# A change to a kernel

A Trainium2 kernel in raw Bass for eight cores. Each change is traced through the code before it is run; then its result is given, and at the end why.

## The inputs

From the reference program:

~~~python
kernel_name = 'mk_recurrent_d1_jaxref_2048_92a1a1'
def setup_inputs(seed: int = 0):
    np.random.seed(seed)
    _w = jnp.asarray
    def _L0_attn_setup():
        import jax, jax.numpy as jnp
        import numpy as np
        import math
        D_MODEL = 2048
        NUM_HEAD = 16
        HEAD_DIM = D_MODEL // NUM_HEAD
        def _trunc_normal(key, shape, std):
            return jax.random.truncated_normal(key, -3.0, 3.0, shape, dtype=jnp.float32) * std
        key = jax.random.key(seed)
        kx, kp, ko = jax.random.split(key, 3)
        b, s = (4, 2048)
        x = jax.random.normal(kx, (b, s, D_MODEL), dtype=jnp.float32)
        sigma_p = math.sqrt(2.0 / (D_MODEL + 3 * D_MODEL))
        w_project = _trunc_normal(kp, (3 * D_MODEL, D_MODEL), sigma_p)
        sigma_o = math.sqrt(2.0 / (D_MODEL + D_MODEL))
        w_out = _trunc_normal(ko, (D_MODEL, D_MODEL), sigma_o)
        return {'x': x, 'w_project': w_project, 'w_out': w_out}
    _L0_attn_in = _L0_attn_setup()
    def _L0_ffn_setup():
        import jax, jax.numpy as jnp
        import numpy as np
        ZERO_POINT = 128.0
        def _dequant(wq, scale):
            return (wq.astype(jnp.float32) - ZERO_POINT) * scale[:, None]
        key = jax.random.key(seed)
        ks = jax.random.split(key, 7)
        H, I = (2048, 8192)
        B, S = (2, 2048)
        hidden_state = jax.random.normal(ks[0], (B, S, H), dtype=jnp.float32)
        gate_w = jax.random.randint(ks[1], (I, H), 0, 256, dtype=jnp.int32)
        up_w = jax.random.randint(ks[2], (I, H), 0, 256, dtype=jnp.int32)
        down_w = jax.random.randint(ks[3], (H, I), 0, 256, dtype=jnp.int32)
        gate_scale = jax.random.uniform(ks[4], (I,), dtype=jnp.float32) * 0.02
        up_scale = jax.random.uniform(ks[5], (I,), dtype=jnp.float32) * 0.02
        down_scale = jax.random.uniform(ks[6], (H,), dtype=jnp.float32) * 0.02
        return {'hidden_state': hidden_state, 'gate_w': gate_w, 'gate_scale': gate_scale, 'up_w': up_w, 'up_scale': up_scale, 'down_w': down_w, 'down_scale': down_scale}
    _L0_ffn_in = _L0_ffn_setup()
    _d = {
        "L0_attn_x": _L0_attn_in["x"],
        "L0_attn_w_project": _L0_attn_in["w_project"],
        "L0_attn_w_out": _L0_attn_in["w_out"],
        "L0_ffn_gate_w": _L0_ffn_in["gate_w"],
        "L0_ffn_gate_scale": _L0_ffn_in["gate_scale"],
        "L0_ffn_up_w": _L0_ffn_in["up_w"],
        "L0_ffn_up_scale": _L0_ffn_in["up_scale"],
        "L0_ffn_down_w": _L0_ffn_in["down_w"],
        "L0_ffn_down_scale": _L0_ffn_in["down_scale"],
    }
    _x0 = _d["L0_attn_x"]
    _d["L0_attn_x"] = jax.random.normal(jax.random.fold_in(jax.random.key(seed), 1), (16, 2048, 2048), dtype=_x0.dtype)
    del _x0
    return _d
~~~

## The kernel

This version passes the check below. Parts that the changes do not touch are left out, as marked.

~~~python
import numpy as np
import ml_dtypes
from contextlib import ExitStack
import concourse.bass as bass
import concourse.mybir as mybir
from concourse.bass_utils import run_bass_kernel_spmd
F32 = mybir.dt.float32
BF16 = mybir.dt.bfloat16
I32 = mybir.dt.int32
AF = mybir.ActivationFunctionType
ALU = mybir.AluOpType
AX = mybir.AxisListType
bfloat16 = ml_dtypes.bfloat16
D = 2048
S = 2048
NH = 16
IFF = 8192
NCORE = 8
NSEQ = 2
DC = D // 128
ICN = IFF // 128
NT = S // 128
NG = NSEQ * NH
# ... lines 24 to 32 stand in the diff
KQ_SLOTS = (5, 7, 8, 10, 11, 12, 14, 15)
V_SLOTS = (0, 1, 2, 3, 4, 6, 9, 13)
LN_SLOTS = sorted([16 * gi for gi in range(1, 14)] + [16 * gi + 7 for gi in (11, 12, 13)])
def acc_uses_of_prologue():
    return [("K", 0, 0), ("Q", 0, 0)] + [("V", 0, tt) for tt in range(OPEN - 1)]
# ... lines 38 to 46 left out
def ln_slot(g):
    for k, first in enumerate(LN_SLOTS):
        if first <= g < first + 6:
            return NT + k, g - first
    return None, None
def acc_uses_of_slot(g):
    out = []
    if g < NSLOT:
# ... lines 55 to 61 left out
        elif gi + 1 < NG:
            if i in KQ_SLOTS:
                j = KQ_SLOTS.index(i)
                out.append(("KQ"[j % 2], gi + 1, j // 2))
            elif pair < NG // 2:
                out.append(("V", pair, (gi % 2) * 8 + V_SLOTS.index(i)))
# ... lines 68 to 70 left out
def pt_uses_of_slot(g):
# ... lines 72 to 74 left out
    u, at = ln_slot(g)
    if at in (4, 5):
        out.append(("L", u, at - 4))
# ... lines 78 to 81 left out
    ACC[use] = len(ACC)
PTU = {}
for use in [("L", tt, half) for tt in range(OPEN) for half in range(2)] + [
# ... lines 85 to 90 stand in the diff
    nc = bass.Bass("TRN2", target_bir_lowering=False, dynamic_dma_scratch_size=2048)
    x_in = nc.dram_tensor("x", [NSEQ, S, D], F32, kind="ExternalInput")
    xT_in = nc.dram_tensor("xT", [NSEQ, D, S], F32, kind="ExternalInput")
    wqk_in = nc.dram_tensor("wqk", [NH, 2, 128, D], F32, kind="ExternalInput")
    wv_in = nc.dram_tensor("wv", [NH // 2, 128, 2 * D], F32, kind="ExternalInput")
    wo_in = nc.dram_tensor("wo", [DC, 128, D], F32, kind="ExternalInput")
    wg_in = nc.dram_tensor("wg", [ICN, 128, D], I32, kind="ExternalInput")
    wu_in = nc.dram_tensor("wu", [ICN, 128, D], I32, kind="ExternalInput")
    wd_in = nc.dram_tensor("wd", [DC, 4, 128, D], I32, kind="ExternalInput")
    gs_in = nc.dram_tensor("gs", [128, ICN], F32, kind="ExternalInput")
    us_in = nc.dram_tensor("us", [128, ICN], F32, kind="ExternalInput")
    ds_in = nc.dram_tensor("ds", [128, DC], F32, kind="ExternalInput")
    mask_in = nc.dram_tensor("mask", [128, 128], BF16, kind="ExternalInput")
    ident_in = nc.dram_tensor("ident", [128, 128], BF16, kind="ExternalInput")
# ... lines 105 to 110 stand in the diff
    gs_sb = sb("gs_sb", [128, ICN], F32, c0)
    us_sb = sb("us_sb", [128, ICN], F32, c0 + 256)
    ds_sb = sb("ds_sb", [128, DC], F32, c0 + 512)
    mask_sb = sb("mask_sb", [128, 128], BF16, c0 + 576)
    ident_sb = sb("ident_sb", [128, 128], BF16, c0 + 832)
    c1 = c0 + 1088
    bnst = [sb(f"bnst{p}", [128, 24], F32, c1 + 96 * p) for p in range(2)]
    c2 = c1 + 192
    mv = [sb(f"mv{p}", [128, 2], F32, c2 + 32 * p) for p in range(2)]
    lnv = [sb(f"lnv{p}", [128, 1], F32, c2 + 64 + 32 * p) for p in range(2)]
    rstd = [sb(f"rstd{p}", [128, 1], F32, c2 + 128 + 32 * p) for p in range(2)]
    nmx = [sb(f"nmx{p}", [128, 1], F32, c2 + 192 + 32 * p) for p in range(2)]
    zs = [sb(f"zs{p}", [128, 1], F32, c2 + 256 + 32 * p) for p in range(2)]
    rz = [sb(f"rz{p}", [128, 1], F32, c2 + 320 + 32 * p) for p in range(2)]
    eps_sb = sb("eps_sb", [128, 1], F32, c2 + 384)
    X = c2 + 416
    xnT = sb("xnT", [128, NT, DC, 128], BF16, X)
    act_x = sb("act_x", [128, CH // 128, DC, 128], BF16, X)
    act_ao = sb("act_ao", [128, NH, CH], BF16, X)
    raw_i = [sb(f"raw_i{k}", [128, D], I32, X + 32768 + 8192 * k) for k in range(RAW)]
    raw_f = [sb(f"raw_f{k}", [128, D], F32, X + 32768 + 8192 * k) for k in range(RAW)]
    H = X + 65536
    h_all = sb("h_all", [128, ICN, CH], BF16, H)
    q_sb = [sb(f"q_sb{k}", [128, S], BF16, H + 4096 * k) for k in range(2)]
    k_sb = [sb(f"k_sb{k}", [128, S], BF16, H + 8192 + 4096 * k) for k in range(2)]
    v_sb = [sb(f"v_sb{k}", [128, NT, 256], BF16, at) for k, at in enumerate(
        (H + 16384, H + 24576, H + 131072 + 12288))]
    wqk_sb = [sb(f"wqk_sb{k}", [128, 2, DC, 128], BF16, H + 32768 + 8192 * k) for k in range(2)]
    wv_sb = [sb(f"wv_sb{k}", [128, DC, 256], BF16, H + 49152 + 8192 * k) for k in range(2)]
    B2 = H + 65536
    p_sb = [sb(f"p_sb{k}", [128, S], F32, B2 + 8192 * k) for k in range(2)]
    pn_sb = [sb(f"pn_sb{k}", [128, S], BF16, B2 + 16384 + 4096 * k) for k in range(2)]
    pT = [sb("pT_even", [128, 12, 512], BF16, B2 + 24576), sb("pT_odd", [128, 16, 512], BF16, B2 + 36864)]
    ao_st = [sb(f"ao_st{k}", [128, 512], BF16, B2 + 53248 + 1024 * k) for k in range(2)]
    F2 = H + 131072
# ... lines 146 to 159 stand in the diff
            return es.enter_context(nc.semaphore(name))
        ps = es.enter_context(nc.psum_tensor("ps", [128, 4096], F32))
        def s_psum(i, lo, hi):
            base = (i % 2) * 1024 if i < 8 else 0
            return ps[:, base + lo:base + hi]
        def pt_psum(r):
            b = 4 + r % 2
            return ps[:, b * 512:(b + 1) * 512].bitcast(BF16)
        def acc_psum(r, lo, hi):
            b = 6 + r % 2
            return ps[:, b * 512 + lo:b * 512 + hi]
        ident_ld, mask_ld, scale_ld = sem("ident_ld"), sem("mask_ld"), sem("scale_ld")
        xa_in = [sem(f"xa_in{k}") for k in range(3)]
        xb_in = sem("xb_in")
        xnd_out = sem("xnd_out")
        xnT_in = [sem(f"xnT_in{k}") for k in range(4)]
        wqk_in_done = [sem(f"wqk_ld{k}") for k in range(2)]
# ... lines 177 to 183 stand in the diff
        act_lnv, act_rstd, act_exp = sem("act_lnv"), sem("act_rstd"), sem("act_exp")
        act_pt, act_acc, act_silu = sem("act_pt"), sem("act_acc"), sem("act_silu")
        dve_eps, dve_bn, dve_mv, dve_xn = sem("dve_eps"), sem("dve_bn"), sem("dve_mv"), sem("dve_xn")
        dve_max, dve_rz, dve_pn, dve_pt = sem("dve_max"), sem("dve_rz"), sem("dve_pn"), sem("dve_pt")
# ... lines 188 to 204 stand in the diff
            eng.dma_start(out=xa0[1][:], in_=x_in[0][128:256, :]).then_inc(xa_in[1], 16)
            eng.dma_start(out=mask_sb[:], in_=mask_in.ap()).then_inc(mask_ld, 16)
            for tt in range(2, NT):
                if tt >= 3:
                    eng.wait_ge(dve_xn, tt - 2)
                eng.dma_start(out=xa0[tt % 3][:], in_=x_in[0][tt * 128:(tt + 1) * 128, :]).then_inc(xa_in[tt % 3], 16)
            eng.dma_start(out=gs_sb[:], in_=gs_in.ap()).then_inc(scale_ld, 16)
            eng.dma_start(out=us_sb[:], in_=us_in.ap()).then_inc(scale_ld, 16)
            eng.dma_start(out=ds_sb[:], in_=ds_in.ap()).then_inc(scale_ld, 16)
            for tt in range(NT):
# ... lines 215 to 259 stand in the diff
            def load_wqk(gi):
                if gi >= 2:
                    eng.wait_ge(pe_acc, ACC[("Q", gi - 2, 3)] + 1)
# ... lines 263 to 270 left out
            def store_xn(u):
                half0, half1 = PTU[("L", u, 0)], PTU[("L", u, 1)]
                for r in (half0, half1):
                    eng.wait_ge((act_pt, dve_pt)[r % 2], r // 2 + 1)
# ... lines 275 to 280 stand in the diff
                store_xn(u)
            load_wqk(1)
            load_wv(1)
            for g in range(NSLOT + 2):
# ... lines 285 to 289 left out
                for kind, b, _ in acc_uses_of_slot(g):
                    if kind == "AV":
                        eng.wait_ge(act_acc, ACC[("AV", b, 0)] + 1)
                        s, h, qg = b // 64, (b // 4) % NH, b % 4
                        eng.dma_start(out=aod[s, :, h, qg * 512:(qg + 1) * 512], in_=ao_st[b % 2][:]
                                      ).then_inc(ao_out[b % 2], 16)
                for kind, u, half in pt_uses_of_slot(g):
                    if kind == "L" and half == 1:
# ... lines 298 to 303 stand in the diff
                eng.dma_start(out=yT_out[q // 2, ot * 128:(ot + 1) * 128, (q % 2) * CH:(q % 2 + 1) * CH],
                              in_=xt_sb[n % 2][:]).then_inc(y_out[n % 2], 16)
        def vector_prog(eng):
# ... lines 307 to 314 left out
            def normalise(u, xt, xn):
                p = u % 2
                eng.wait_ge(act_rstd, u + 1)
                eng.tensor_scalar(xn[:], xt[:], mv[p][:, 0:1], rstd[p][:], ALU.subtract, ALU.mult).then_inc(dve_xn, 1)
            def evacuate_pt(use):
                kind, a, b = use
# ... lines 321 to 324 left out
                if kind == "P":
# ... lines 326 to 330 left out
                    dst = pT[blk % 2][:, 8 * b:8 * b + n, (i % 4) * 128:(i % 4 + 1) * 128]
                    eng.tensor_copy(dst, pt_psum(r)[:, 0:n * 128].rearrange("p (k t) -> p k t", t=128)
                                    ).then_inc(dve_pt, 1)
                else:
                    if a >= NT + 1:
                        eng.wait_ge(xnd_out, 16 * a)
# ... lines 337 to 350 stand in the diff
                bn_half(tt, xa0[tt % 3], 0)
                bn_half(tt, xa0[tt % 3], 1)
                bn_final(tt)
            def normalise_tile(tt):
                if tt >= 2:
                    eng.wait_ge(pe_pt, PTU[("L", tt - 2, 1)] + 1)
                normalise(tt, xa0[tt % 3], xn0[tt % 2])
            bn_tile(0)
            for tt in range(OPEN):
                bn_tile(tt + 1)
                normalise_tile(tt)
                if tt:
                    evacuate_pt(("L", tt - 1, 1))
            evacuate_pt(("L", OPEN - 1, 1))
            for g in range(NSLOT + 2):
                i = g % NT
                if g < NSLOT:
                    w = (i + 1) * 128
                    eng.wait_ge(pe_s, g + 1)
                    eng.reduce_max(nmx[g % 2][:], s_psum(i, 0, w), axis=AX.X, negate=True).then_inc(dve_max, 1)
                if 1 <= g <= NSLOT:
# ... lines 372 to 378 left out
                    eng.tensor_scalar(pn_sb[a % 2][:, 0:w], p_sb[a % 2][:, 0:w], rz[a % 2][:], None,
                                      ALU.mult, ALU.bypass).then_inc(dve_pn, 1)
                u, at = ln_slot(g)
                if at == 0:
                    eng.wait_ge(xb_in, 16 * (u - NT + 1))
                    bn_half(u, xa1, 0)
                if at == 1:
                    bn_half(u, xa1, 1)
                    bn_final(u)
                if at == 3:
# ... lines 389 to 398 left out
                if g == NSLOT - 12:
                    convert(0)
                if g == NSLOT - 9:
                    convert(1)
                if g == NSLOT - 6:
                    convert(2)
# ... lines 405 to 433 stand in the diff
                eng.wait_ge(dve_mv, u + 1)
                eng.activation(lnv[p][:], mv[p][:, 1:2], AF.Ln, bias=eps_sb[:]).then_inc(act_lnv, 1)
                eng.wait_ge(act_lnv, u + 1)
                eng.activation(rstd[p][:], lnv[p][:], AF.Exp, scale=-0.5).then_inc(act_rstd, 1)
            def evacuate_pt(use):
                kind, a, b = use
# ... lines 440 to 443 left out
                if kind == "P":
# ... lines 445 to 449 left out
                    dst = pT[blk % 2][:, 8 * b:8 * b + n, (i % 4) * 128:(i % 4 + 1) * 128]
                    eng.activation(dst, pt_psum(r)[:, 0:n * 128].rearrange("p (k t) -> p k t", t=128),
                                   AF.Copy).then_inc(act_pt, 1)
                else:
                    if a >= NT + 1:
                        eng.wait_ge(xnd_out, 16 * a)
                    dst = xnT[:, a, 8 * b:8 * b + 8, :] if a < NT else xs1[:, 8 * b:8 * b + 8, :]
                    eng.activation(dst, pt_psum(r).rearrange("p (k t) -> p k t", t=128), AF.Copy).then_inc(act_pt, 1)
            def evacuate_acc(use):
                kind, a, b = use
                r = ACC[use]
                eng.wait_ge(pe_acc, r + 1)
                if kind == "V":
                    if a >= 3:
                        eng.wait_ge(pe_acc, ACC[("AV", (2 * a - 5) * 4 + 3, 0)] + 1)
                    eng.activation(v_sb[a % 3][:, b, :], acc_psum(r, 0, 256), AF.Copy).then_inc(act_acc, 1)
                elif kind == "K":
                    eng.activation(k_sb[a % 2][:, b * 512:(b + 1) * 512], acc_psum(r, 0, 512), AF.Copy
                                   ).then_inc(act_acc, 1)
                elif kind == "Q":
                    eng.activation(q_sb[a % 2][:, b * 512:(b + 1) * 512], acc_psum(r, 0, 512), AF.Copy,
                                   scale=SM_SCALE).then_inc(act_acc, 1)
                else:
                    if a >= 2:
                        eng.wait_ge(ao_out[a % 2], 16 * (a // 2))
                    eng.activation(ao_st[a % 2][:], acc_psum(r, 0, 512), AF.Copy).then_inc(act_acc, 1)
            eng.wait_ge(dve_eps, 1)
            inv_std(0)
            for tt in range(OPEN):
                inv_std(tt + 1)
                evacuate_pt(("L", tt, 0))
            for use in acc_uses_of_prologue():
                evacuate_acc(use)
            for g in range(NSLOT + 2):
# ... lines 484 to 495 left out
                u, at = ln_slot(g)
                if at == 2:
                    inv_std(u)
                for use in pt_uses_of_opening(g):
                    evacuate_pt(use)
                for use in acc_uses_of_opening(g):
                    evacuate_acc(use)
# ... lines 503 to 526 stand in the diff
                if r >= 2:
                    eng.wait_ge((act_pt, dve_pt)[r % 2], r // 2)
                for k in range(n):
                    mm = eng.transpose(pt_psum(r)[:, k * 128:(k + 1) * 128],
                                       src[:, (first + k) * 128:(first + k + 1) * 128], ident_sb[:])
                mm.then_inc(pe_pt, 1)
# ... lines 533 to 535 left out
            def project(use):
                kind, a, b = use
                r = ACC[use]
                acc_free(r)
                s = (2 * a if kind == "V" else a) // NH
                if s == 0:
                    last = ("L", b if kind == "V" else 4 * b + 3, 1)
# ... lines 543 to 546 left out
                else:
                    eng.wait_ge(xnT_in[b // 4 if kind == "V" else b], 64)
                if kind == "V":
                    eng.wait_ge(wv_in_done[a % 2], 16 * (a // 2 + 1))
                    for dc in range(DC):
                        mm = eng.matmul(acc_psum(r, 0, 256), xnT[:, b, dc, :], wv_sb[a % 2][:, dc, :],
                                        start=(dc == 0), stop=(dc == DC - 1))
                else:
                    eng.wait_ge(wqk_in_done[a % 2], 32 * (a // 2 + 1))
                    for dc in range(DC):
                        mm = eng.matmul(acc_psum(r, 0, 512).rearrange("p (a t) -> p a t", t=128),
                                        wqk_sb[a % 2][:, "QK".index(kind), dc, :], xnT[:, 4 * b:4 * b + 4, dc, :],
                                        start=(dc == 0), stop=(dc == DC - 1))
                mm.then_inc(pe_acc, 1)
            def weighted_sum(blk):
# ... lines 562 to 573 left out
                for kb in range(4 * qg + 4):
                    lo = max(0, kb - 4 * qg) * 128
                    mm = eng.matmul(acc_psum(r, lo, 512), v[:, kb, off:off + 128], pT[blk % 2][:, kb, lo:512],
                                    start=(kb == 0), stop=(kb == 4 * qg + 3))
                mm.then_inc(pe_acc, 1)
# ... lines 579 to 593 left out
            def turn_tile(tt):
                eng.wait_ge(dve_xn, tt + 1)
                transposes(("L", tt, 0), xn0[tt % 2], 0, 8)
                transposes(("L", tt, 1), xn0[tt % 2], 8, 8)
            for tt in range(OPEN):
                turn_tile(tt)
            for use in acc_uses_of_prologue():
                project(use)
            for g in range(NSLOT + 2):
                if g < NSLOT:
                    scores(g)
                for use in pt_uses_of_slot(g):
                    kind, a, b = use
                    if kind == "P":
# ... lines 608 to 620 left out
                    project(use)
            eng.wait_ge(act_exp, NSLOT)
            eng.wait_ge(act_acc, len(ACC))
# ... lines 624 to 638 stand in the diff
                            eng.wait_ge(dve_wb, u + 1)
                            for dc in range(DC):
# ... lines 641 to 664 stand in the diff
                            for c in range(16):
# ... lines 666 to 672 stand in the diff
        with nc.Block() as block:
            @block.sync
            def _(eng):
# ... lines 676 to 689 left out
def kernel(L0_attn_x, L0_attn_w_project, L0_attn_w_out, L0_ffn_gate_w,
# ... lines 691 to 699 left out
    wg = np.asarray(L0_ffn_gate_w, dtype=np.int32).reshape(ICN, 128, DC, 128)
    wg = np.ascontiguousarray(wg.transpose(0, 3, 2, 1).reshape(ICN, 128, D))
    wu = np.asarray(L0_ffn_up_w, dtype=np.int32).reshape(ICN, 128, DC, 128)
    wu = np.ascontiguousarray(wu.transpose(0, 3, 2, 1).reshape(ICN, 128, D))
    wd = np.asarray(L0_ffn_down_w, dtype=np.int32).reshape(DC, 128, 4, 16, 128)
    wd = np.ascontiguousarray(wd.transpose(0, 2, 4, 3, 1).reshape(DC, 4, 128, D))
    gs = np.ascontiguousarray(np.asarray(L0_ffn_gate_scale, dtype=np.float32).reshape(ICN, 128).T)
# ... lines 707 to 718 left out
~~~

## The check

Each version is built for the chip and then run in the instruction-level simulator with its race detector on. The run must end, and the outputs must be finite and agree with the reference within bounds. A version can fail by a data race, a semaphore race, a deadlock, NaN or inf, wrong values, a read of memory that it has not written, or a refusal by the build. The simulator fills memory that was never written with NaN and refuses most reads of bytes that still belong to an earlier tile.

## Change 1, to the kernel above

~~~diff
--- before.py
+++ after.py
@@ -24,9 +24,23 @@
 NSLOT = NG * NT
 CH = 1024
 NCH = NSEQ * S // CH
-UNITS = 2 * ICN + 5 * DC
+GU = 2 * ICN
+DOWN = 5 * DC
+STEPS = ICN + DC
 RAW = 3
 WB = 4
+WB0 = 6
+NM = 7
+CWS = 8
+FAST = ICN
+CW_CHUNK = FAST * NM
+AX_OF = (4, 5, 6, 1, 0, 2, 3)
+UNIT_OF = [(0, w) for w in range(GU + DOWN)] + [(q, GU + w) for q in range(1, NCH) for w in range(DOWN)]
+BASE = [UNIT_OF.index((q, GU)) for q in range(NCH)]
+XC_ITEMS = [(q, j, mi) for q in range(1, NCH) for j in range(4) for mi in range(NM)]
+XC_SLOT = {}
+for n, item in enumerate(XC_ITEMS):
+    XC_SLOT[(32, 256, 288)[n // 28] + n % 28] = item
 SM_SCALE = 1.0 / float(np.sqrt(128))
 LN_EPS = 1e-5
 OPEN = 4
@@ -85,6 +99,19 @@
         u for g in range(NSLOT + 2) for u in pt_uses_of_slot(g) + pt_uses_of_opening(g)]:
     PTU[use] = len(PTU)
 LAST_PROJECTION = max(ACC[("V", NG // 2 - 1, 15)], ACC[("Q", NG - 1, 3)])
+def set_count(q, step):
+    if q == 0:
+        return step + 1
+    return STEPS + (q - 1) * DC + step - FAST + 1
+def silu_count(q, step):
+    return step + 1 if q == 0 else STEPS + (q - 1) * DC + step - FAST + 1
+def wb_slot(u):
+    q, w = UNIT_OF[u]
+    return w % WB0 if w < GU else (w - GU) % WB
+def xc_counts(q):
+    items = [it for it in XC_ITEMS if it[0] <= q]
+    plain = sum(it[2] in (3, 5) for it in items)
+    return len(items) - plain, plain
 def pt_evacs(r):
     return (r + 2) // 2, (r + 1) // 2
 def build_nc():
@@ -105,6 +132,8 @@
     yT_out = nc.dram_tensor("yT", [NSEQ, D, S], F32, kind="ExternalOutput")
     xnd = nc.dram_tensor("xnd", [NSEQ, NT, 128, D], BF16, kind="Internal")
     aod = nc.dram_tensor("aod", [NSEQ, 128, NH, S], BF16, kind="Internal")
+    cwd = nc.dram_tensor("cwd", [FAST // 2, 2, NM, 128, 1024], BF16, kind="Internal")
+    xcd = nc.dram_tensor("xcd", [NCH - 1, NM, 128, 4, 1024], BF16, kind="Internal")
     def sb(name, shape, dtype, off):
         return nc.alloc_sbuf_tensor_at(name, shape, dtype, offset=off)
     c0 = 3072
@@ -146,14 +175,24 @@
     xa0 = [sb(f"xa0_{k}", [128, D], F32, at) for k, at in enumerate((F2, F2 + 12288, B2 + 36864 + 8192))]
     xn0 = [sb(f"xn0_{k}", [128, D], BF16, at) for k, at in enumerate((F2 + 8192, B2 + 55296))]
     silu_sb = sb("silu_sb", [128, CH], BF16, F2)
-    g_sb = sb("g_sb", [128, CH], F32, F2 + 2048)
-    xt_sb = [sb(f"xt_sb{k}", [128, CH], F32, F2 + 6144 + 4096 * k) for k in range(2)]
-    wb = [sb(f"wb{k}", [128, DC, 128], BF16, (X + 57344 + 4096 * k) if k < 2 else (F2 + 14336 + 4096 * (k - 2)))
-          for k in range(WB)]
+    sg_sb = sb("sg_sb", [128, 2, CH], BF16, F2)
+    wb_at = [X + 57344, X + 61440, F2 + 4096, F2 + 8192, F2 + 12288, F2 + 16384]
+    wb = [sb(f"wb{k}", [128, DC, 128], BF16, at) for k, at in enumerate(wb_at)]
+    cw = [sb(f"cw{k}", [128, 8, 128], BF16, wb_at[k // 2] + 2048 * (k % 2)) for k in range(CWS)]
+    ax = [sb(f"ax{k}", [128, 4, 8, 128], BF16, X + 8192 * k) for k in range(NM)]
+    g_sb = sb("g_sb", [128, CH], F32, F2 + 12288)
+    xt_sb = [sb(f"xt_sb{k}", [128, CH], F32, F2 + 16384 + 4096 * k) for k in range(2)]
+    cst = [sb(f"cst{k}", [128, 8, 128], BF16, F2 + 20480 + 2048 * k) for k in range(2)]
+    w_sb = sb("w_sb", [128, 512], F32, F2 + 12288)
+    w2_sb = sb("w2_sb", [128, 512], F32, F2 + 14336)
+    s1_sb = sb("s1_sb", [128, 512], F32, F2 + 16384)
+    s3_sb = sb("s3_sb", [128, 512], F32, F2 + 18432)
+    s4_sb = sb("s4_sb", [128, 512], F32, F2 + 24576)
+    xst = [sb(f"xst{k}", [128, 8, 128], BF16, B2 + 59392 + 2048 * k) for k in range(2)]
     xa1 = sb("xa1", [128, D], F32, F2)
     xn1 = sb("xn1", [128, D], BF16, F2 + 8192)
     xs1 = sb("xs1", [128, DC, 128], BF16, B2 + 55296)
-    assert B2 + 55296 + 4096 <= F2 and F2 + 22528 <= 229344, F2 + 22528
+    assert B2 + 63488 <= F2 and F2 + 26624 <= 229344, F2 + 26624
     es = ExitStack()
     with es:
         def sem(name):
@@ -177,7 +216,15 @@
         wv_in_done = [sem(f"wv_ld{k}") for k in range(2)]
         ao_out = [sem(f"ao_out{k}") for k in range(2)]
         raw_in = [sem(f"raw_in{k}") for k in range(RAW)]
-        act_in = sem("act_in")
+        act_in, ao_in = sem("act_in"), sem("ao_in")
+        ax_in = [sem(f"ax_in{k}") for k in range(NM)]
+        cw_in = [sem(f"cw_in{k}") for k in range(CWS)]
+        xst_out = [sem(f"xst_out{k}") for k in range(2)]
+        cst_out = [sem(f"cst_out{k}") for k in range(2)]
+        xplain_out, cplain_out = sem("xplain_out"), sem("cplain_out")
+        pool_x, pool_w = sem("pool_x"), sem("pool_w")
+        pe_cw, act_s, act_sq = sem("pe_cw"), sem("act_s"), sem("act_sq")
+        dve_w, dve_c, dve_h = sem("dve_w"), sem("dve_c"), sem("dve_h")
         xt_in = [sem(f"xt_in{k}") for k in range(2)]
         y_out = [sem(f"y_out{k}") for k in range(2)]
         pe_s, pe_pt, pe_acc, pe_unit = sem("pe_s"), sem("pe_pt"), sem("pe_acc"), sem("pe_unit")
@@ -188,17 +235,25 @@
         dve_wb, dve_set, dve_y = sem("dve_wb"), sem("dve_set"), sem("dve_y")
         def unit_of_step(q, step):
             if step < ICN:
-                return q * UNITS + 2 * step, 2
-            return q * UNITS + 2 * ICN + 5 * (step - ICN), 5
+                return 2 * step
+            return BASE[q] + 5 * (step - ICN)
         def unit_source(u):
-            w = u % UNITS
-            if w < 2 * ICN:
+            w = UNIT_OF[u][1]
+            if w < GU:
                 return (wg_in, wu_in)[w % 2][w // 2], False
-            ot, part = (w - 2 * ICN) // 5, (w - 2 * ICN) % 5
+            ot, part = (w - GU) // 5, (w - GU) % 5
             order = (4, 0, 1, 2, 3) if ot == DC - 1 else (0, 1, 2, 3, 4)
             if order[part] == 4:
                 return wo_in[ot], True
             return wd_in[ot, order[part]], False
+        def product(f, mi):
+            b = (NM * f + mi) % 8
+            return ps[:, b * 512:(b + 1) * 512]
+        def quad_read(eng, f, k):
+            if f % 2:
+                eng.wait_ge(act_sq, 4 * (f // 2) + k)
+            elif f:
+                eng.wait_ge(dve_h, 4 * (f // 2 - 1) + k)
         def sync_prog(eng):
             eng.dma_start(out=ident_sb[:], in_=ident_in.ap()).then_inc(ident_ld, 16)
             eng.dma_start(out=xa0[0][:], in_=x_in[0][0:128, :]).then_inc(xa_in[0], 16)
@@ -215,45 +270,86 @@
                 eng.wait_ge(dve_xn, NT + tt)
                 eng.dma_start(out=xa1[:], in_=x_in[1][tt * 128:(tt + 1) * 128, :]).then_inc(xb_in, 16)
             eng.wait_ge(xnd_out, 16 * 2 * NT)
+            eng.wait_ge(pool_x, xc_counts(1)[0])
+            eng.wait_ge(xplain_out, 16 * xc_counts(1)[1])
             for tt in range(NT):
                 if tt % 4 == 0:
                     eng.wait_ge(pe_acc, ACC[("Q", NH - 1, tt // 4)] + 1)
                 eng.dma_start(out=xnT[:, tt], in_=xnd[1, tt].rearrange("p (c t) -> p c t", c=DC)
                               ).then_inc(xnT_in[tt // 4], 16)
             eng.wait_ge(pe_acc, LAST_PROJECTION + 1)
-            def load_act_x(q):
-                for tt in range(CH // 128):
-                    eng.dma_start(out=act_x[:, tt],
-                                  in_=xnd[q // 2, (q % 2) * 8 + tt].rearrange("p (c t) -> p c t", c=DC)
-                                  ).then_inc(act_in, 16)
             def load_xt(n):
                 q, ot = n // DC, n % DC
                 if n >= 2:
                     eng.wait_ge(y_out[n % 2], 16 * (n // 2))
+                if ot < 2 and q:
+                    eng.wait_ge(dve_h, 4 * (FAST // 2) * q)
+                if n < 2:
+                    eng.wait_ge(pool_w, 10 * (ICN // 2))
+                    eng.wait_ge(cplain_out, 16 * 4 * (ICN // 2))
+                    for k in range(2):
+                        eng.wait_ge(cst_out[k], 16 * 5 * (ICN // 2))
                 eng.dma_start(out=xt_sb[n % 2][:],
                               in_=xT_in[q // 2, ot * 128:(ot + 1) * 128, (q % 2) * CH:(q % 2 + 1) * CH]
                               ).then_inc(xt_in[n % 2], 16)
-            load_act_x(0)
-            for u in range(NCH * UNITS):
-                q, w = u // UNITS, u % UNITS
-                if w == 2 * ICN + 7:
-                    eng.wait_ge(pe_unit, q * UNITS + 2 * ICN)
+            def load_ao(q):
+                if q == 0:
+                    eng.wait_ge(pe_unit, GU)
                     for k in range(2):
                         eng.wait_ge(ao_out[k], 16 * 2 * NG)
-                    for k in range(8):
-                        eng.dma_start(out=act_ao[:, 2 * k:2 * k + 2, :],
-                                      in_=aod[q // 2, :, 2 * k:2 * k + 2, (q % 2) * CH:(q % 2 + 1) * CH]
-                                      ).then_inc(act_in, 16)
-                if w >= 2 * ICN and (w - 2 * ICN) % 5 == 2:
-                    load_xt(q * DC + (w - 2 * ICN) // 5)
-                if q and w == 2:
-                    eng.wait_ge(pe_unit, q * UNITS - 4)
-                    load_act_x(q)
+                else:
+                    eng.wait_ge(pe_cw, CW_CHUNK * q)
+                for k in range(8):
+                    eng.dma_start(out=act_ao[:, 2 * k:2 * k + 2, :],
+                                  in_=aod[q // 2, :, 2 * k:2 * k + 2, (q % 2) * CH:(q % 2 + 1) * CH]
+                                  ).then_inc(ao_in, 16)
+            def load_unit(u):
+                q, w = UNIT_OF[u]
                 if u >= RAW:
                     eng.wait_ge(dve_wb, u - RAW + 1)
+                if q and w < GU + RAW:
+                    eng.wait_ge(pe_cw, CW_CHUNK * q - 4)
                 src, is_float = unit_source(u)
                 dst = (raw_f if is_float else raw_i)[u % RAW]
                 eng.dma_start(out=dst[:], in_=src).then_inc(raw_in[u % RAW], 16)
+            def load_down(q):
+                for v in range(DOWN):
+                    if v == 7:
+                        load_ao(q)
+                    if v % 5 == 3:
+                        load_xt(q * DC + v // 5)
+                    load_unit(BASE[q] + v)
+            def load_fast(q):
+                end = BASE[q - 1] + DOWN
+                for mi in range(NM):
+                    a = AX_OF[mi]
+                    if a >= 4:
+                        eng.wait_ge(dve_wb, max(u for u in range(end - RAW, end) if u % RAW == a - 4) + 1)
+                    else:
+                        eng.wait_ge(pe_unit, end - 4)
+                    eng.dma_start(out=ax[a][:].rearrange("p t c j -> p (t c j)"),
+                                  in_=xcd[q - 1, mi].rearrange("p t f -> p (t f)")).then_inc(ax_in[a], 16)
+                for k in range(CW_CHUNK):
+                    c = (q - 1) * CW_CHUNK + k
+                    if k < CWS:
+                        eng.wait_ge(pe_unit, end - WB + k // 2 + 1)
+                    else:
+                        eng.wait_ge(pe_cw, c - CWS + 1)
+                    eng.dma_start(out=cw[k % CWS][:].rearrange("p c j -> p (c j)"),
+                                  in_=cwd[k // (2 * NM), k // NM % 2, k % NM]).then_inc(cw_in[k % CWS], 16)
+            eng.wait_ge(pool_x, xc_counts(NCH - 1)[0])
+            eng.wait_ge(xplain_out, 16 * xc_counts(NCH - 1)[1])
+            for tt in range(CH // 128):
+                eng.dma_start(out=act_x[:, tt], in_=xnd[0, tt].rearrange("p (c t) -> p c t", c=DC)
+                              ).then_inc(act_in, 16)
+            for u in range(GU):
+                load_unit(u)
+            load_down(0)
+            for k in range(2):
+                eng.wait_ge(xst_out[k], 16 * xc_counts(NCH - 1)[0] // 2)
+            for q in range(1, NCH):
+                load_fast(q)
+                load_down(q)
             for k in range(2):
                 eng.wait_ge(y_out[k], 16 * NCH * DC // 2)
         def gpsimd_prog(eng):
@@ -275,6 +371,44 @@
                 src = xnT[:, u] if u < NT else xs1[:]
                 eng.dma_start(out=xnd[u // NT, u % NT].rearrange("p (c t) -> p c t", c=DC), in_=src
                               ).then_inc(xnd_out, 16)
+            def combine_x(q, j, mi):
+                n = XC_ITEMS.index((q, j, mi))
+                if q == 2 and j == 0 and mi == 0:
+                    for k in range(4):
+                        eng.wait_ge(xnT_in[k], 64)
+                first = (q % 2) * 8 + j
+                lo0, hi0 = xnT[:, first, 0:8, :], xnT[:, first, 8:16, :]
+                lo1, hi1 = xnT[:, first + 4, 0:8, :], xnT[:, first + 4, 8:16, :]
+                dst = xcd[q - 1, mi, :, j].rearrange("p (c t) -> p c t", c=8)
+                if mi in (3, 5):
+                    eng.dma_start(out=dst, in_=lo0 if mi == 3 else hi1).then_inc(xplain_out, 16)
+                    return
+                a, b, op = ((hi0, lo0, ALU.subtract), (lo1, hi1, ALU.subtract), (lo0, hi1, ALU.add),
+                            None, (lo0, lo1, ALU.add), None, (hi0, hi1, ALU.add))[mi]
+                done = sum(it[2] not in (3, 5) for it in XC_ITEMS[:n])
+                if done >= 2:
+                    eng.wait_ge(xst_out[done % 2], 16 * (done // 2))
+                eng.tensor_tensor(xst[done % 2][:], a, b, op).then_inc(pool_x, 1)
+                eng.wait_ge(pool_x, done + 1)
+                eng.dma_start(out=dst, in_=xst[done % 2][:]).then_inc(xst_out[done % 2], 16)
+            def combine_w(t, part):
+                u0, u1 = 4 * t + part, 4 * t + 2 + part
+                eng.wait_ge(dve_wb, u1 + 1)
+                lo0, hi0 = wb[u0 % WB0][:, 0:8, :], wb[u0 % WB0][:, 8:16, :]
+                lo1, hi1 = wb[u1 % WB0][:, 0:8, :], wb[u1 % WB0][:, 8:16, :]
+                for mi in range(NM):
+                    dst = cwd[t, part, mi].rearrange("p (c j) -> p c j", c=8)
+                    if mi < 2:
+                        eng.dma_start(out=dst, in_=hi1 if mi == 0 else lo0).then_inc(cplain_out, 16)
+                        continue
+                    a, b, op = (None, None, (lo0, hi1, ALU.add), (lo1, hi1, ALU.add), (lo1, lo0, ALU.subtract),
+                                (lo0, hi0, ALU.add), (hi0, hi1, ALU.subtract))[mi]
+                    done = 10 * t + 5 * part + mi - 2
+                    if done >= 2:
+                        eng.wait_ge(cst_out[done % 2], 16 * (done // 2))
+                    eng.tensor_tensor(cst[done % 2][:], a, b, op).then_inc(pool_w, 1)
+                    eng.wait_ge(pool_w, done + 1)
+                    eng.dma_start(out=dst, in_=cst[done % 2][:]).then_inc(cst_out[done % 2], 16)
             load_wqk(0)
             load_wv(0)
             for u in range(OPEN):
@@ -298,6 +432,11 @@
                         store_xn(u)
                 if g + OPEN < NT:
                     store_xn(g + OPEN)
+                if g in XC_SLOT:
+                    combine_x(*XC_SLOT[g])
+            for t in range(ICN // 2):
+                for part in range(2):
+                    combine_w(t, part)
             for n in range(NCH * DC):
                 q, ot = n // DC, n % DC
                 eng.wait_ge(dve_y, n + 1)
@@ -337,14 +476,72 @@
                     dst = xnT[:, a, 8 * b:8 * b + 8, :] if a < NT else xs1[:, 8 * b:8 * b + 8, :]
                     eng.tensor_copy(dst, pt_psum(r).rearrange("p (k t) -> p k t", t=128)).then_inc(dve_pt, 1)
             def convert(u):
-                if u >= WB:
-                    eng.wait_ge(pe_unit, u - WB + 1)
+                q, w = UNIT_OF[u]
+                if q and w < GU + WB:
+                    eng.wait_ge(pe_cw, CW_CHUNK * q - CWS + 2 * (w - GU) + 2)
+                else:
+                    used = [x for x in range(max(0, u - WB0), u) if wb_slot(x) == wb_slot(u)]
+                    if used:
+                        eng.wait_ge(pe_unit, used[-1] + 1)
+                        if used[-1] < GU:
+                            t, up = used[-1] // 4, used[-1] % 2
+                            eng.wait_ge(pool_w, 10 * t + 5 + 5 * up)
+                            eng.wait_ge(cplain_out, 16 * (4 * t + 2 + 2 * up))
                 eng.wait_ge(raw_in[u % RAW], 16 * (u // RAW + 1))
-                dst = wb[u % WB][:].rearrange("p c j -> p (c j)")
+                dst = wb[wb_slot(u)][:].rearrange("p c j -> p (c j)")
                 if unit_source(u)[1]:
                     eng.tensor_copy(dst, raw_f[u % RAW][:]).then_inc(dve_wb, 1)
                 else:
                     eng.tensor_scalar(dst, raw_i[u % RAW][:], -128.0, None, ALU.add, ALU.bypass).then_inc(dve_wb, 1)
+            def plain_product(ic):
+                eng.wait_ge(act_silu, ic + 1)
+                eng.wait_ge(pe_unit, 2 * ic + 2)
+                base = (ic % 2) * 2048 + 1024
+                eng.scalar_tensor_tensor(h_all[:, ic, :], ps[:, base:base + 1024], us_sb[:, ic:ic + 1],
+                                         silu_sb[:], ALU.mult, ALU.mult).then_inc(dve_set, 1)
+            def down_product(q, ot):
+                m, n = q * STEPS + ICN + ot, q * DC + ot
+                base = (m % 2) * 2048 + 1024
+                eng.wait_ge(act_silu, silu_count(q, ICN + ot))
+                eng.wait_ge(pe_unit, BASE[q] + 5 * ot + 5)
+                eng.tensor_tensor(g_sb[:], g_sb[:], ps[:, base:base + 1024], ALU.mult).then_inc(dve_set, 1)
+                eng.wait_ge(dve_set, set_count(q, ICN + ot))
+                eng.wait_ge(xt_in[n % 2], 16 * (n // 2 + 1))
+                eng.tensor_tensor(xt_sb[n % 2][:], xt_sb[n % 2][:], g_sb[:], ALU.add).then_inc(dve_y, 1)
+            def fast_quads(q, step):
+                f = (q - 1) * FAST + step
+                if step == 0:
+                    eng.wait_ge(dve_y, q * DC)
+                eng.wait_ge(act_s, 3 * f + 3)
+                quad_read(eng, f, 4)
+                eng.tensor_tensor(w_sb[:], s1_sb[:], s4_sb[:], ALU.add).then_inc(dve_w, 1)
+                eng.tensor_tensor(w2_sb[:], s1_sb[:], s3_sb[:], ALU.add).then_inc(dve_w, 1)
+                eng.wait_ge(dve_w, 2 * f + 2)
+                def up_product(row, col, src, c):
+                    if step % 2:
+                        ic = step - 1 + row
+                        eng.wait_ge(dve_c, c)
+                        if row and not col:
+                            eng.wait_ge(act_sq, 4 * (f // 2) + 4)
+                        eng.scalar_tensor_tensor(
+                            h_all[:, ic, col * 512:(col + 1) * 512], src[:], us_sb[:, ic:ic + 1],
+                            sg_sb[:, row, col * 512:(col + 1) * 512], ALU.mult, ALU.mult).then_inc(dve_h, 1)
+                eng.wait_ge(pe_cw, NM * f + 4)
+                eng.tensor_tensor(s4_sb[:], s4_sb[:], product(f, 3), ALU.add).then_inc(dve_c, 1)
+                eng.tensor_tensor(w2_sb[:], w2_sb[:], product(f, 3), ALU.subtract).then_inc(dve_c, 1)
+                up_product(1, 0, s4_sb, 6 * f + 1)
+                eng.wait_ge(pe_cw, NM * f + 5)
+                eng.wait_ge(dve_c, 6 * f + 2)
+                eng.tensor_tensor(w2_sb[:], w2_sb[:], product(f, 4), ALU.add).then_inc(dve_c, 1)
+                eng.wait_ge(pe_cw, NM * f + 6)
+                eng.tensor_tensor(s3_sb[:], s3_sb[:], product(f, 5), ALU.add).then_inc(dve_c, 1)
+                eng.tensor_tensor(w_sb[:], w_sb[:], product(f, 5), ALU.subtract).then_inc(dve_c, 1)
+                up_product(1, 1, w2_sb, 6 * f + 3)
+                up_product(0, 1, s3_sb, 6 * f + 4)
+                eng.wait_ge(pe_cw, NM * f + 7)
+                eng.wait_ge(dve_c, 6 * f + 5)
+                eng.tensor_tensor(w_sb[:], w_sb[:], product(f, 6), ALU.add).then_inc(dve_c, 1)
+                up_product(0, 0, w_sb, 6 * f + 6)
             eng.memset(eps_sb[:], LN_EPS).then_inc(dve_eps, 1)
             def bn_tile(tt):
                 eng.wait_ge(xa_in[tt % 3], 16 * (tt // 3 + 1))
@@ -405,29 +602,25 @@
             eng.wait_ge(scale_ld, 48)
             for k in range(2):
                 eng.wait_ge(ao_out[k], 16 * 2 * NG)
-            for v in range(NCH * UNITS + 1):
-                q, w = (v - 1) // UNITS, (v - 1) % UNITS
-                if v and w < 2 * ICN and w % 2 == 1:
-                    ic = w // 2
-                    m = q * (ICN + DC) + ic
-                    eng.wait_ge(act_silu, m + 1)
-                    eng.wait_ge(pe_unit, v)
-                    base = (m % 2) * 2048 + 1024
-                    eng.scalar_tensor_tensor(h_all[:, ic, :], ps[:, base:base + 1024], us_sb[:, ic:ic + 1],
-                                             silu_sb[:], ALU.mult, ALU.mult).then_inc(dve_set, 1)
-                if v and w >= 2 * ICN and (w - 2 * ICN) % 5 == 4:
-                    ot = (w - 2 * ICN) // 5
-                    m = q * (ICN + DC) + ICN + ot
-                    n = q * DC + ot
-                    base = (m % 2) * 2048 + 1024
-                    eng.wait_ge(act_silu, m + 1)
-                    eng.wait_ge(pe_unit, v)
-                    eng.tensor_tensor(g_sb[:], g_sb[:], ps[:, base:base + 1024], ALU.mult).then_inc(dve_set, 1)
-                    eng.wait_ge(dve_set, m + 1)
-                    eng.wait_ge(xt_in[n % 2], 16 * (n // 2 + 1))
-                    eng.tensor_tensor(xt_sb[n % 2][:], xt_sb[n % 2][:], g_sb[:], ALU.add).then_inc(dve_y, 1)
-                if v + 3 < NCH * UNITS and v < NCH * UNITS:
+            for k in range(2):
+                eng.wait_ge(xst_out[k], 16 * xc_counts(NCH - 1)[0] // 2)
+            for v in range(GU + DOWN + 1):
+                if v and v <= GU and v % 2 == 0:
+                    plain_product(v // 2 - 1)
+                if v > GU and (v - GU) % 5 == 0:
+                    down_product(0, (v - GU) // 5 - 1)
+                if v + 3 < GU + DOWN:
                     convert(v + 3)
+            for q in range(1, NCH):
+                for step in range(FAST):
+                    fast_quads(q, step)
+                for v in range(3):
+                    convert(BASE[q] + v)
+                for v in range(DOWN + 1):
+                    if v and v % 5 == 0:
+                        down_product(q, v // 5 - 1)
+                    if v + 3 < DOWN:
+                        convert(BASE[q] + v + 3)
         def scalar_prog(eng):
             def inv_std(u):
                 p = u % 2
@@ -503,24 +696,55 @@
                 if g + OPEN + 1 < NT:
                     inv_std(g + OPEN + 1)
             eng.wait_ge(scale_ld, 48)
+            def fast_copies(q, step):
+                f = (q - 1) * FAST + step
+                eng.wait_ge(pe_cw, NM * f + 1)
+                quad_read(eng, f, 1)
+                eng.activation(s4_sb[:], product(f, 0), AF.Copy).then_inc(act_s, 1)
+                eng.wait_ge(pe_cw, NM * f + 2)
+                quad_read(eng, f, 3)
+                if step == 0:
+                    eng.wait_ge(y_out[0], 16 * q * DC // 2)
+                eng.activation(s3_sb[:], product(f, 1), AF.Copy).then_inc(act_s, 1)
+                eng.wait_ge(pe_cw, NM * f + 3)
+                if f:
+                    eng.wait_ge(dve_w, 2 * f)
+                eng.activation(s1_sb[:], product(f, 2), AF.Copy).then_inc(act_s, 1)
+            def fast_silu(q, step):
+                f = (q - 1) * FAST + step
+                if f:
+                    eng.wait_ge(dve_h, 4 * (f // 2))
+                for k, (row, col, src, c) in enumerate(((1, 0, s4_sb, 1), (1, 1, w2_sb, 3),
+                                                        (0, 1, s3_sb, 4), (0, 0, w_sb, 6))):
+                    eng.wait_ge(dve_c, 6 * f + c)
+                    eng.activation(sg_sb[:, row, col * 512:(col + 1) * 512], src[:], AF.Silu,
+                                   scale=gs_sb[:, step + row:step + row + 1]).then_inc(act_sq, 1)
             for q in range(NCH):
-                for step in range(ICN + DC):
-                    m = q * (ICN + DC) + step
+                for step in range(STEPS):
+                    m = q * STEPS + step
                     base = (m % 2) * 2048
-                    u0, n = unit_of_step(q, step)
-                    if m:
-                        eng.wait_ge(dve_set, m)
-                    if step < ICN:
-                        eng.wait_ge(pe_unit, u0 + 1)
+                    if step >= ICN:
+                        ot = step - ICN
+                        eng.wait_ge(pe_unit, BASE[q] + 5 * ot + (5 if ot == DC - 1 else 4))
+                        if ot:
+                            eng.wait_ge(dve_y, q * DC + ot)
+                        else:
+                            eng.wait_ge(pool_w, 10 * (ICN // 2))
+                            eng.wait_ge(cplain_out, 16 * 4 * (ICN // 2))
+                            if q:
+                                eng.wait_ge(dve_h, 4 * (FAST // 2) * q)
+                        eng.activation(g_sb[:], ps[:, base:base + 1024], AF.Silu, scale=ds_sb[:, ot:ot + 1]
+                                       ).then_inc(act_silu, 1)
+                    elif q == 0:
+                        eng.wait_ge(pe_unit, 2 * step + 1)
+                        if step:
+                            eng.wait_ge(dve_set, step)
                         eng.activation(silu_sb[:], ps[:, base:base + 1024], AF.Silu, scale=gs_sb[:, step:step + 1]
                                        ).then_inc(act_silu, 1)
                     else:
-                        ot = step - ICN
-                        eng.wait_ge(pe_unit, u0 + (5 if ot == DC - 1 else 4))
-                        if q * DC + ot:
-                            eng.wait_ge(dve_y, q * DC + ot)
-                        eng.activation(g_sb[:], ps[:, base:base + 1024], AF.Silu, scale=ds_sb[:, ot:ot + 1]
-                                       ).then_inc(act_silu, 1)
+                        fast_copies(q, step)
+                        if step % 2 == 0:
+                            fast_silu(q, step)
         def tensor_prog(eng):
             def transposes(use, src, first, n):
                 r = PTU[use]
@@ -624,15 +848,46 @@
             na, nd = pt_evacs(len(PTU) - 1)
             eng.wait_ge(act_pt, na)
             eng.wait_ge(dve_pt, nd)
+            def product_read(f, mi):
+                if mi < 3:
+                    eng.wait_ge(act_s, 3 * f + mi + 1)
+                else:
+                    eng.wait_ge(dve_c, 6 * f + (2, 3, 5, 6)[mi - 3])
+            def set_free(q, step):
+                if q and step in (FAST, FAST + 1):
+                    for c in range(CW_CHUNK * q - 8, CW_CHUNK * q):
+                        if (c % 8) // 4 == step - FAST:
+                            product_read(c // NM, c % NM)
+                elif q * STEPS + step >= 2:
+                    before = q * STEPS + step - 2
+                    eng.wait_ge(dve_set, set_count(before // STEPS, before % STEPS))
+            def fast_products(q, step):
+                f = (q - 1) * FAST + step
+                for mi in range(NM):
+                    c = NM * f + mi
+                    k = NM * step + mi
+                    if k < 8:
+                        eng.wait_ge(dve_set, set_count(q - 1, STEPS - 2 + k // 4))
+                    else:
+                        product_read((c - 8) // NM, (c - 8) % NM)
+                    if step == 0:
+                        eng.wait_ge(ax_in[AX_OF[mi]], 16 * q)
+                    eng.wait_ge(cw_in[c % CWS], 16 * (c // CWS + 1))
+                    for dc in range(8):
+                        mm = eng.matmul(product(f, mi).rearrange("p (a t) -> p a t", t=128), cw[c % CWS][:, dc, :],
+                                        ax[AX_OF[mi]][:, :, dc, :], start=(dc == 0), stop=(dc == 7))
+                    mm.then_inc(pe_cw, 1)
             for q in range(NCH):
-                for step in range(ICN + DC):
-                    m = q * (ICN + DC) + step
+                for step in range(STEPS):
+                    m = q * STEPS + step
                     base = (m % 2) * 2048
-                    u0, n = unit_of_step(q, step)
-                    if m >= 2:
-                        eng.wait_ge(dve_set, m - 1)
+                    if step < FAST and q:
+                        fast_products(q, step)
+                        continue
+                    set_free(q, step)
+                    u0 = unit_of_step(q, step)
                     if step == 0:
-                        eng.wait_ge(act_in, 256 * q + 128)
+                        eng.wait_ge(act_in, 128)
                     if step < ICN:
                         for part in range(2):
                             u = u0 + part
@@ -641,24 +896,27 @@
                                 for j in range(2):
                                     lo = base + part * 1024 + j * 512
                                     mm = eng.matmul(ps[:, lo:lo + 512].rearrange("p (a t) -> p a t", t=128),
-                                                    wb[u % WB][:, dc, :], act_x[:, 4 * j:4 * j + 4, dc, :],
+                                                    wb[wb_slot(u)][:, dc, :], act_x[:, 4 * j:4 * j + 4, dc, :],
                                                     start=(dc == 0), stop=(dc == DC - 1))
                             mm.then_inc(pe_unit, 1)
                         continue
                     ot = step - ICN
                     order = (4, 0, 1, 2, 3) if ot == DC - 1 else (0, 1, 2, 3, 4)
-                    if ot == 0:
-                        eng.wait_ge(dve_set, q * (ICN + DC) + ICN)
                     for pos, part in enumerate(order):
                         u = u0 + pos
                         eng.wait_ge(dve_wb, u + 1)
+                        if ot == 0 and part == 3:
+                            if q:
+                                eng.wait_ge(dve_h, 4 * (FAST // 2) * q)
+                            else:
+                                eng.wait_ge(dve_set, ICN)
                         if part == 4:
                             if ot == 0:
-                                eng.wait_ge(act_in, 256 * (q + 1))
+                                eng.wait_ge(ao_in, 128 * (q + 1))
                             for hh in range(NH):
                                 for j in range(2):
                                     lo = base + 1024 + j * 512
-                                    mm = eng.matmul(ps[:, lo:lo + 512], wb[u % WB][:, hh, :],
+                                    mm = eng.matmul(ps[:, lo:lo + 512], wb[wb_slot(u)][:, hh, :],
                                                     act_ao[:, hh, j * 512:(j + 1) * 512],
                                                     start=(hh == 0), stop=(hh == NH - 1))
                         else:
@@ -666,7 +924,7 @@
                                 for j in range(2):
                                     lo = base + j * 512
                                     ic = part * 16 + c
-                                    mm = eng.matmul(ps[:, lo:lo + 512], wb[u % WB][:, c, :],
+                                    mm = eng.matmul(ps[:, lo:lo + 512], wb[wb_slot(u)][:, c, :],
                                                     h_all[:, ic, j * 512:(j + 1) * 512],
                                                     start=(ic == 0), stop=(ic == ICN - 1))
                         mm.then_inc(pe_unit, 1)
~~~

### Trace

1. The hunks, in order.
- Constants: GU=128, DOWN=80, STEPS=80, six plain weight slots (WB0), NM=7 products, CWS=8, and a slot table XC_SLOT.
- Helpers: set_count, silu_count, wb_slot, xc_counts.
- DRAM scratch cwd and xcd.
- SBUF: wb moved and grown to six; new cw, ax, cst, xst, w, w2, s1, s3, s4, sg; g_sb and xt_sb moved.
- Semaphores for the new streams.
- sync_prog: xt, ao, unit and fast loads reordered.
- gpsimd: combine_x, combine_w.
- vector: convert waits, fast_quads.
- scalar: fast_copies, fast_silu.
- tensor: fast_products over all eight banks, and new waits for the plain phases.

2. Addresses. c0=3072, c2=4352, X=4768, H=70304, F2=201376. F2+26624=228000, below 229344.
- Offsets from F2: sg 0–4096; wb2 4096; wb3 8192; wb4 12288; wb5 16384–20480.
- g_sb 12288–16384, so it is wb4. xt_sb0 16384–20480, so it is exactly wb5. xt_sb1 20480–24576, so it is cst0 and cst1.
- w and w2 lie on g_sb; s1 and s3 on xt_sb0; s4 at 24576.
- xst at B2+59392–63488 lies inside the later h_all.
The space fits. Every alias needs an ordered hand-over.

3. Does combine_x read xnT before it is written or after it is replaced? q=1 runs at slots 32–59 and reads sequence-0 tiles 8–15. gpsimd has already waited on both evacuations of each tile in `store_xn`, the last at g=11. The sync reload waits `pool_x` 20 and `xplain_out` 16*8. q=2 plain DMAs cannot be issued before `xnT_in` reaches 64, so that count is exact. q=2 and q=3 read sequence 1, tiles 0–7 and 8–15. act_x and raw loads wait for 60 and 16*24, the totals. h_all writes wait for both `xst_out` at 480. Closed.

4. Early converts: convert(2) at g=506 writes wb2, inside old xa1. Its raw load follows `xnd_out` 512, which implies that tile 31 was normalised, transposed and stored. wb4 and wb5 lie in v_sb[2]; convert(4) and (5) follow the full `ao_out` waits. Closed.

5. Reuse of wb in the plain phase. convert(6) has used=[0]; it waits pe_unit 1, pool_w 5, cplain_out 32. combine_w(0,0) reads units 0 and 2, increments pool_w to 5 and issues two plain DMAs. For u=127, x=121: t=30, up=1, pool_w 310, cplain_out 16*124. The counts match.
Can `cplain_out` at 16*(4t+2) be met by combine_w(t,1)'s DMAs? Those may be issued before convert(4t+6) waits. Before issuing them, gpsimd waits at done=10t+4 for `cst_out[0]` at 16*(5t+2), so the cst DMA of done=10t+2, issued after the plains, is complete. The Trainium skill's DMA page says that SWDGE posts +1 on all 16 engines and that each is a strongly ordered write, landing after every earlier write of that engine. So the earlier two DMAs have landed. On that reading it closes; a detector that does not credit this order might object.

6. Hand-over of wb5 to xt_sb0. Slot 5 holds units 5, 11, ..., 125 (125=6*20+5). PE reads `wb[wb_slot(u)]` for unit 125, the up projection of ic=62. That read is finished only when pe_unit reaches 126.
The first writer of xt_sb0 is load_xt(0), called in load_down(0) at v=3 by `if v % 5 == 3: load_xt(q * DC + v // 5)`, before `load_unit(BASE[q] + v)`. What has sync waited for?
- load_unit(130), the preceding call: `dve_wb` 128.
- load_xt(0): n<2, so pool_w 640, cplain_out 2048, both cst_out 2560. The dve_h wait needs q>0. y_out needs n>=2.
- load_ao(0)'s `pe_unit, GU` is at v==7, later on the queue.
So no direct wait on pe_unit has been made.

7. Is a PE completion implied through dve_wb 128? That is convert(127), run at v=124. Before it, plain_product(61) waits pe_unit 124, and convert(127) itself waits pe_unit 122 (slot 1, x=121). Earlier converts wait for less: convert(125) waits for unit 119. So dve_wb 128 proves only units 0–123 finished. Through pool_w 640? combine_w(31,0) and (31,1) wait `dve_wb` 127 and 128, plus their own cst_out and pool_w; nothing of PE. The cplain and cst completions are the same chain.
Through scalar? act_silu 62 in plain_product(61) follows pe_unit 123. Nothing reaches 126. The wait that would (convert(128): x=126, pe_unit 127) is first seen by load_unit(131), which stands after load_xt(0).
Thus the DMA writing `xt_sb[0]` and PE's matmuls reading wb5 for unit 125 have no order. By time, pool's last ten combines probably outlast two PE units, so the values may survive; that is not an ordering.

8. The sibling aliases. xt_sb1 over cst is covered by the full cst_out totals. g_sb over wb4: ACT waits pe_unit BASE+4, pool_w and cplain, so all plain reads are done. In q>=1, xt loads with ot<2 wait dve_h 128*q, and s3 waits y_out[0]. Closed.

9. Fast phase. ax 0–3 lie on act_ao, whose last reader in ot=15 is the first unit (order 4,0,...); pe_unit end-4 covers it. ax 4–6 are raw slots, waited by dve_wb. Their last use is products mi 0–2, so `CW_CHUNK*q - 4` frees them for raw loads. cw k=0..7 lie in wb0–3 with waits end-WB+k//2+1. cwd index k//14, k//7%2, k%7 matches (t, part, mi).

10. Banks: product c uses bank c%8. Product k<8 waits set_count of the last two down steps, and later ones wait for the reader of c-8. Scalar's and vector's accesses in a bank follow pe_cw. The Winograd sums: s4+p3 is row 1, col 0; w2−p3+p4 is (1,1); s3+p5 is (0,1); w−p5+p6 is (0,0), each read behind its dve_c count. quad_read orders overwriting s4 and s3 after the silu or product that reads them. No cycle shows: odd steps' copies wait on act_sq already issued on the same engine.

11. Weighing. The only unordered pair found is step 7: the xt load into xt_sb[0] against PE's read of wb5 for unit 125. It is missing on every schedule as an ordering, though timing may hide it. The cplain count of step 5 is a lesser suspicion. The forecast is a data race reported by the detector.

Verdict before the run: it fails with a data race (chance of passing: 22 in 100).

### Result

The version failed with a data race.

~~~text
RaceCondition: Single-core race (core 0)
WRITE(xt_sb0_121) without proper synchronization with prior op READ(wb5_104) which is PE instruction #20130, but this WRITE is only synchronized with PE instructions through #20096. The current op is SDMA packets on HWDGE queue of SP (qSPDynamicHW) engines 0,1,2,3,4,5,6,7,8,9,10,11,12,13,14,15 (#192 on engine 0).
Prior Instruction I-49092 :  PE Matmult out=[dt.float32@ps_set+1536:[[4096, 128], [1, 512]]] in=[dt.bfloat16@act_x_64_set+8192:[[16384, 128], [2048, 4], [1, 128]], dt.bfloat16@wb5_104_set:[[2048, 128], [1, 128]]] start_tensor_calc=True stop_tensor_calc=False tile_size=(128, 128) tile_position=(0, 0) 
Current Instruction I-501 :  SP DMACopy out=[dt.float32@xt_sb0_121_set:[[1024, 128], [1, 1024]]] in=[dt.float32@xT_set:[[2048, 128], [1, 1024]]] queue=qSPDynamicHW mode=Copy oob_is_err=True cce_op=AluOpType.bypass single_packet=False ant_dge_precooked=True  update:S[xt_in0]+=16
~~~

## Trying a fix

Step 7 found this fault: I-501 is the DMA of `load_xt(0)` writing `xt_sb0`, and PE #20130 is a matmul of unit 125 reading `wb5`. The queue is ordered only through PE #20096. `pe_unit` at `GU` must precede the first loads.

~~~diff
--- before.py
+++ after.py
@@ -286,4 +286,5 @@
                     eng.wait_ge(dve_h, 4 * (FAST // 2) * q)
                 if n < 2:
+                    eng.wait_ge(pe_unit, GU)
                     eng.wait_ge(pool_w, 10 * (ICN // 2))
                     eng.wait_ge(cplain_out, 16 * 4 * (ICN // 2))
~~~

The wait for `pe_unit` 128 covers unit 125, whose completion is count 126. It cannot close a cycle: units 126 and 127 were loaded before this call, and the `pool_w` total already needs `dve_wb` 128. The `g_sb`, `cst` and later-chunk hand-overs have their waits. The remaining risk is a hidden second fault, in the `cplain_out` order of step 5 or in the fast phase, whose code runs only after this point. Chance of passing: 75 in 100.

The patched version passed the check.

The pass confirms the added wait at this hand-over; it tests no smaller count, and the patched version was not run on a chip. The patch cures the fault. In the cause, "`pe_unit` at `GU` must precede the first loads" is too strong: 126 before `load_xt(0)` is enough. Beyond what the hand-over needs, waiting for 128 gives up overlap of that load with units 126 and 127; the change stays whole. The check reports no other place.

## Why change 1 failed

The rule comes from the message and the code: a write needs a semaphore path from an earlier reader on another engine. Before the change none was needed here, because `xt_sb` ended at `F2 + 14336`, where the third of four weight slots began. The Trainium skill's overview calls unsynced concurrent access to the same memory a real hazard. On a chip nothing orders the pair either; whether the DMA would land early is timing (not run).

The trace in hindsight. The verdict before the run was right. Steps 6 and 7 decided it.

Step 6 is false in "pool_w 640": `10 * (ICN // 2)` is 10·32 = 320. Step 7 repeats it in "Through pool_w 640?". The argument does not depend on that number, because `combine_w` holds no PE wait.

Step 7's "probably outlast two PE units" is a timing guess. Step 5's doubt about `cplain_out` is settled for this checker: the patched version keeps those waits and is accepted. That leaves the chip unproved by any run. The trace named no other fault.

To carry over. When one address range passes from weight slots read by the PE to a DMA destination, name the last PE unit that reads that slot and check that the issuing queue has already waited for that unit's count, directly or through engines that waited for it. A count of converted weights shows that they were written; of the PE's reads it covers only those that the converting engine had waited for, directly or through engines that waited for them, here units 0 to 123.
